# A change to a kernel

A Trainium2 kernel in raw Bass. Each change is traced through the code before it is run; then its result is given, and at the end why.

## The inputs

The reference program's inputs, by name, type and shape:

~~~text
x: float32 [8, 256, 128]
ctx_1024: float32 [8, 256, 128]
L0_attn_W_qkv: float32 [384, 128]
L0_attn_b_qkv: float32 [384]
L0_attn_W_out: float32 [128, 128]
L0_attn_b_out: float32 [128]
L0_xattn_Wq: float32 [128, 128]
L0_xattn_bq: float32 [128]
L0_xattn_Wk: float32 [128, 128]
L0_xattn_bk: float32 [128]
L0_xattn_Wv: float32 [128, 128]
L0_xattn_bv: float32 [128]
L0_ffn_scores: float32 [512, 8]
L0_ffn_expert_weights: float32 [512, 2]
L0_ffn_top_experts: int32 [512, 2]
L0_ffn_w1: float32 [128, 1024]
L0_ffn_w2: float32 [1024, 128]
L1_attn_W_qkv: float32 [384, 128]
L1_attn_b_qkv: float32 [384]
L1_xattn_Wq: float32 [128, 128]
L1_xattn_bq: float32 [128]
L1_xattn_Wk: float32 [128, 128]
L1_xattn_bk: float32 [128]
L1_xattn_Wv: float32 [128, 128]
L1_xattn_bv: float32 [128]
L1_xattn_Wo: float32 [128, 128]
L1_xattn_bo: float32 [128]
L1_ffn_routing_token: float32 [128]
L1_ffn_gamma_l: float32 [128]
L1_ffn_w1_l: float32 [64, 128]
L1_ffn_b1_l: float32 [64]
L1_ffn_w2_l: float32 [128, 64]
L1_ffn_b2_l: float32 [128]
L1_ffn_gamma_h: float32 [128]
L1_ffn_w1_h: float32 [512, 128]
L1_ffn_b1_h: float32 [512]
L1_ffn_w2_h: float32 [128, 512]
L1_ffn_b2_h: float32 [128]
~~~

## The kernel

This version passes the check below. Parts that the changes do not touch are left out, as marked.

~~~python
import concourse.bass as bass
from concourse import mybir
from contextlib import ExitStack
import numpy as np
fp32 = mybir.dt.float32
bf16 = mybir.dt.bfloat16
int32 = mybir.dt.int32
ALU = mybir.AluOpType
ACT = mybir.ActivationFunctionType
AX = mybir.AxisListType
B, S, D = 8, 256, 128
P = 128
NT = S // P
# ... lines 14 to 43 left out
FIRST = (0, 1, B)
AHEAD = 2
AHEAD_C = 3
SELF = (0, 2)
def build(nc, t):
    ctx = ExitStack()
    with ctx:
# ... lines 51 to 56 left out
        x_all = sb("x_all", [P, B * NT, D])
# ... lines 58 to 112 left out
        z_mv = sb("z_mv", [P, B, NT, 2])
# ... lines 114 to 116 left out
        xr_scale = sb("xr_scale", [P, B, NT])
        xr = sb("xr", [P, 2, NT, D])
# ... lines 119 to 163 left out
        stats_ready, mv_ready, rstd_step, rstd_ready, xn_ready = (
            sem("stats_ready"), sem("mv_ready"), sem("rstd_step"), sem("rstd_ready"), sem("xn_ready"))
        xnT_psum, xnT_ready, qk_psum, qk_ready = sem("xnT_psum"), sem("xnT_ready"), sem("qk_psum"), sem("qk_ready")
# ... lines 167 to 179 left out
        probT_psum, probT_ready, o1_psum, inv1_ready, x_mid = (
            sem("probT_psum"), sem("probT_ready"), sem("o1_psum"), sem("inv1_ready"), sem("x_mid"))
# ... lines 182 to 185 left out
        d_in, d_folded, s_tok_ready, z_stats_ready, z_mv_ready, s_raw_ready, rn_step, rn_ready = (
            sem("d_in"), sem("d_folded"), sem("s_tok_ready"), sem("z_stats_ready"), sem("z_mv_ready"), sem("s_raw_ready"), sem("rn_step"), sem("rn_ready"))
        mask_ready, others_psum, rank_ready, rank_psum = sem("mask_ready"), sem("others_psum"), sem("rank_ready"), sem("rank_psum")
        xr_ready, xrT_psum, xrT_ready = sem("xr_ready"), sem("xrT_psum"), sem("xrT_ready")
# ... lines 190 to 206 left out
        def prepared(i, lo):
            if lo == 0 and i + 3 < B + AHEAD:
                return i + 3
            if lo == B and lo + AHEAD_C <= i + 3 < lo + B:
                return item(i + 3)
            return None
        def v_count(n):
            return n + 1 if n < B else max(B, n + 1 - B)
        def in_middle(n):
            return B + AHEAD <= n < 3 * B + AHEAD_C
# ... lines 217 to 219 left out
        def at(lo, first, second):
            return second if lo else first
        def steps_of(lo):
            return range(-3, B) if lo == 0 else range(B - 1, 2 * B)
        def item(m):
            return m if m < B else m + 2 * B
# ... lines 226 to 229 left out
        def last_tiles(b):
            return tiles(3 * B + b)
# ... lines 232 to 250 left out
        def split(eng, m):
            n, u = m, m % 2
            eng.wait_ge(qk_ready, 2 * item(m) + 2)
            if m >= 1:
                eng.wait_ge(parts_ready, m)
            if m >= 2:
                wait_stacked(eng, m - 2)
            eng.tensor_copy(parts[:, u, :, 0, :], qkf[:, u]).then_inc(part1_ready, 1)
            eng.wait_ge(part1_ready, n + 1)
            eng.tensor_tensor(rest[:, :, :], qkf[:, u], parts[:, u, :, 0, :], ALU.subtract).then_inc(rest_ready, 1)
            eng.tensor_tensor(parts[:, u, :, 1, :], qkf[:, u], parts[:, u, :, 0, :], ALU.subtract).then_inc(rest_ready, 1)
            eng.wait_ge(rest_ready, 2 * n + 2)
            eng.tensor_tensor(parts[:, u, :, 2, :], rest[:, :, :], parts[:, u, :, 1, :], ALU.subtract).then_inc(parts_ready, 1)
            eng.wait_ge(parts_ready, n + 1)
        @block.sync
        def _(sp):
            def load_x(c):
                tiles = slice(4 * c, 4 * c + 4)
                sp.dma_start(x_all[:, tiles, :], t["x"].rearrange("b (t p) d -> p (b t) d", p=P)[:, tiles, :]).then_inc(x_in[c], 16)
# ... lines 270 to 319 left out
            for c in range(4):
                sp.wait_ge(x_final, 4 * c + 4)
                two = slice(last_tiles(2 * c).start, last_tiles(2 * c + 1).stop)
                sp.dma_start(t["out"].rearrange("b (t p) d -> p (b t) d", p=P)[:, two, :], x_all[:, two, :]).then_inc(out_done[c], 16)
# ... lines 324 to 326 left out
        def _(pool):
# ... lines 328 to 341 left out
            def rstd_step_(n):
                u = n % 2
                pool.wait_ge(mv_ready, NT * (n + 1))
                pool.tensor_scalar(rstd[:, u, :], mv[:, u, :, 1], EPS, None, ALU.add).then_inc(rstd_step, 1)
                pool.wait_ge(rstd_step, n + 1)
                pool.tensor_tensor(rstd[:, u, :], rstd[:, u, :], minus_half[:, 0:NT], ALU.pow).then_inc(rstd_ready, 1)
            def add_bias(m):
                n = item(m)
# ... lines 350 to 352 left out
                x2 = x_all[:, tiles(n), :]
                pool.tensor_tensor(x2, x2, b_vo[:, l, 1:2, :].broadcast_to([P, NT, D]), ALU.add).then_inc(biased, 1)
            def load_first_keys():
                pool.wait_ge(parts_ready, 1)
                for r, (jq, jk) in enumerate(TERMS):
                    pool.dma_start(stack[r::DH, 0, 1], parts[:, 0, 1, jk, :]).then_inc(first_keys, 16)
            def v_ctx_bias(b):
                if b == 0:
                    pool.wait_ge(b_rest_in, 16)
                pool.wait_ge(kv_copied, 2 * b + 2)
                pool.tensor_tensor(v_ctx[:, b], v_ctx[:, b], b_vo[:, 1, 0:1, :].broadcast_to([P, NT, D]), ALU.add).then_inc(v_ctx_ready, 1)
            def mask_of_ranks():
                pool.memset(rank_mask[:, :, :], 0.0).then_inc(mask_ready, 1)
                pool.wait_ge(mask_ready, 1)
                for k in range(NT):
                    pool.affine_select(out=rank_mask[:, k, :], in_=rank_mask[:, k, :], compare_op=ALU.is_ge, fill=JUST_BELOW,
                                       base=-k * P, pattern=[[1, S]], channel_multiplier=-1).then_inc(mask_ready, 1)
                    pool.wait_ge(mask_ready, 2 * k + 2)
                    pool.affine_select(out=rank_mask[:, k, :], in_=rank_mask[:, k, :], compare_op=ALU.not_equal, fill=NEVER_ABOVE,
                                       base=-k * P, pattern=[[1, S]], channel_multiplier=-1).then_inc(mask_ready, 1)
            def z_norms(b):
                pool.wait_ge(z_mv_ready, NT * (b + 1))
                rs, rn, var = z_rstd[:, b, :], rnorm[:, b, :], z_mv[:, b, :, 1]
                if b == B - 1:
                    pool.wait_ge(var_ready, 1)
                else:
                    pool.tensor_scalar(rs, var, EPS, None, ALU.add).then_inc(rn_step, 1)
                    pool.wait_ge(rn_step, 6 * b + 1)
                pool.tensor_tensor(rs, rs, minus_half[:, 0:NT], ALU.pow).then_inc(rn_step, 2 if b == B - 1 else 1)
                pool.wait_ge(rn_step, 6 * b + 2)
                pool.wait_ge(s_raw_ready, NT * (b + 1))
                pool.tensor_tensor(s_tok[:, b, :], s_raw[:, b, :], rs, ALU.mult).then_inc(s_tok_ready, 1)
                pool.tensor_tensor(rn, var, rs, ALU.mult).then_inc(rn_step, 1)
                pool.wait_ge(rn_step, 6 * b + 3)
                pool.tensor_tensor(rn, rn, rs, ALU.mult).then_inc(rn_step, 1)
                pool.wait_ge(rn_step, 6 * b + 4)
                pool.tensor_scalar(rn, rn, float(D), 1e-24, ALU.mult, ALU.max).then_inc(rn_step, 1)
                pool.wait_ge(rn_step, 6 * b + 5)
                pool.tensor_tensor(rn, rn, minus_half[:, 0:NT], ALU.pow).then_inc(rn_step, 1)
                pool.wait_ge(rn_step, 6 * b + 6)
                pool.tensor_tensor(xr_scale[:, b, :], rn, rs, ALU.mult).then_inc(rn_ready, 1)
            def heavy_bias_parts():
                pool.wait_ge(x_mid, 2 * B)
                pool.wait_ge(d_in, 96)
                bias = d_b2[0:3, 0, :]
                pool.memset(bias_rows, 0.0).then_inc(bias_step, 1)
                pool.memset(three_ones, 0.0).then_inc(bias_step, 1)
                pool.tensor_copy(bias_parts[0], bias).then_inc(bias_step, 1)
                pool.wait_ge(bias_step, 3)
                pool.memset(three_ones[0:3, :], 1.0).then_inc(bias_step, 1)
                pool.tensor_tensor(bias_rest, bias, bias_parts[0], ALU.subtract).then_inc(bias_step, 1)
# ... lines 404 to 412 stand in the diff
                i.then_inc(xr_ready, 1)
            def f_rstd_step():
                pool.wait_ge(f_mv_ready, FT)
                pool.tensor_scalar(f_rstd[:, :], f_mv[:, :, 1], EPS, None, ALU.add).then_inc(f_rstd_ready, 1)
                pool.wait_ge(f_rstd_ready, 1)
                pool.tensor_tensor(f_rstd[:, :], f_rstd[:, :], minus_half[:, :], ALU.pow).then_inc(f_rstd_ready, 1)
            for lo in MANY:
                if lo == B:
                    mask_of_ranks()
                    for n in range(B, 3 * B + AHEAD_C):
                        rstd_step_(n)
                        if n == B + 6:
                            f_rstd_step()
                for n in range(lo, lo + B):
                    if n == 0:
                        rstd_step_(0)
                        rstd_step_(1)
# ... lines 430 to 451 stand in the diff
                pool.tensor_tensor(x2, x2, light_copied(b), ALU.add).then_inc(light_added, 1)
        @block.scalar
        def _(act):
            def exps(n, h):
                c = H * n + h
                act.wait_ge(s2_psum, c + 1)
                if c >= 8:
                    act.wait_ge(pv_psum, c // G - 1)
                act.activation(probT[:, c % 8], s2_ps[c % 2][:, :, :], ACT.Exp, scale=DH ** -0.5).then_inc(exp_ready, 1)
            def xnT_copy(n):
                bank = pv_ps[0] if in_middle(n) else prep_ps
                act.wait_ge(xnT_psum, n + 1)
                if n >= 2:
                    if (n - 2) // B == 1:
                        act.wait_ge(qk_psum, n - 1)
                    else:
                        act.wait_ge(v_psum, v_count(n - 2))
                act.activation(xnT[:, n % 2, :], bank[:, 0, :], ACT.Copy).then_inc(xnT_ready, 1)
            def qk_copy(n):
                act.wait_ge(qk_psum, n + 1)
                if n >= 2:
                    if B <= n - 2 < 3 * B:
                        act.wait_ge(sc_psum, n - 2 - B + 1)
                    else:
                        act.wait_ge(parts_ready, many(n - 2) + 1)
                if n == 0:
                    act.wait_ge(w_in, 48)
                for a in range(1 if n // B == 1 else 2):
                    act.activation(qkf[:, n % 2, a, :], prep_ps[:, a, :], ACT.Identity,
                                   bias=b_qkv[:, n // B, a:a + 1]).then_inc(qk_ready, 2 if n // B == 1 else 1)
            def kv_copy(b):
                act.wait_ge(kv_psum, b + 1)
                act.activation(k_ctx[:, S * b:S * b + S], s2_ps[b % 2][:, 0, :], ACT.Identity,
                               bias=b_qkv[:, 1, 1:2]).then_inc(kv_copied, 1)
                act.activation(v_ctx[:, b].rearrange("p t d -> p (t d)"), s2_ps[b % 2][:, 1, :], ACT.Copy).then_inc(kv_copied, 1)
            def max_copy(n, hf):
                act.wait_ge(maxT_psum, 2 * n + hf + 1)
                if n >= 2:
                    act.wait_ge(max_in[(n - 2) % 3][hf], 16 * ((n - 2) // 3 + 1))
                act.activation(maxrow[:, n % 2, hf, :], prep_bf[0:DH, 0, 0:S], ACT.Copy).then_inc(maxT_ready, 1)
            def place_max(n, hf):
                u, s3 = n % 2, n % 3
                act.wait_ge(maxT_ready, 2 * n + hf + 1)
                act.dma_start(max_rows(s3, 0)[:, HP // 2 * hf:HP // 2 * (hf + 1), :], maxrow[:, u, hf, :]).then_inc(max_in[s3][hf], 16)
            def u_copy(n):
                act.wait_ge(pv_psum, NG * n + NG)
                if n >= 2:
                    act.wait_ge(u_psum, n - 1)
                act.activation(uT[:, n % 2], pv_ps[0][:, :, :], ACT.Copy).then_inc(uT_ready, 1)
            def v_copy(m):
                n = item(m)
# ... lines 503 to 514 left out
            def xrT_copy(b):
                act.wait_ge(xrT_psum, b + 1)
# ... lines 517 to 545 left out
            def f_xnT_copy():
                act.wait_ge(f_xnT_psum, 1)
                act.activation(f_xnT[:, :], prep_ps[:, :, :].rearrange("p t q -> p (t q)"), ACT.Copy).then_inc(f_xnT_ready, 1)
            def expert_gelus(first, end):
                for f in range(first, end):
                    act.wait_ge(f_h_psum, f + 1)
                    act.activation(f_hT[:, f, :], s2_ps[f % 2][:, :, :].rearrange("p t q -> p (t q)"),
                                   ACT.Gelu_apprx_tanh).then_inc(f_h_ready, 1)
            def load_ctx(part):
                half = slice(part * B * S // 2, (part + 1) * B * S // 2)
                act.dma_start(ctxT[:, half], t["ctxT"][:, half]).then_inc(ctx_in[part], 16)
            act.wait_ge(x_in[0], 16)
            load_ctx(0)
            load_ctx(1)
            for lo in MANY:
                if lo == B:
                    for i in range(B, 3 * B + 1):
                        expert = i == FFN_STEP
                        if expert:
                            probT_copy(i - 1)
                            softmax_exps(i)
                            f_xnT_copy()
                            expert_gelus(0, 4)
                            for n in ahead(i, 1):
                                qk_copy(n)
                            expert_gelus(4, 6)
                            for n in ahead(i, 2):
                                xnT_copy(n)
                            expert_gelus(6, NF)
                        else:
                            if B <= i - 1 < 3 * B:
                                probT_copy(i - 1)
                            if i == B:
                                u_copy(B - 1)
                            for n in ahead(i, 1):
                                qk_copy(n)
                            if i < 3 * B:
                                softmax_exps(i)
                            for n in ahead(i, 2):
                                xnT_copy(n)
                            if i == B:
                                oT_copy(B - 1)
                kv_done = 0 if lo == 0 else B
                for i in steps_of(lo):
                    x = prepared(i, lo)
                    for h in range(H):
                        if has(i, lo):
                            exps(i, h)
                        if h == 1 and has(i - 1, lo):
                            u_copy(i - 1)
                        if h == 3 and has(i, lo):
# ... lines 597 to 608 stand in the diff
                        if h == 11 and has(i + 1, lo):
                            max_copy(i + 1, 0)
                        if h == 12 and has(i + 1, lo):
                            place_max(i + 1, 0)
                        if h == 11 and has(i - 1, lo):
                            oT_copy(i - 1)
                        if h == 15 and x is not None and has(i + 3, lo):
                            v_copy(i + 3)
                        if h == 0 and lo == B and has(i - 3, lo):
                            xrT_copy(i - 3 - B)
            def shift_exp(j):
                act.wait_ge(shifted_ready, j + 1)
                act.activation(e_row[:, :], shifted[:, :], ACT.Exp).then_inc(e_ready, 1)
            def load_exp(j):
                act.activation(negbias_raw[0:B, 0, j:j + 1], minus_half[0:B, 0:1], ACT.Exp)
            def branch_copy(b):
                act.wait_ge(d_y_psum, 2 * b + 1)
                act.activation(heavy[:, NT * b:NT * b + NT, :], heavy_bank(b), ACT.Copy).then_inc(heavy_copied, 1)
                act.wait_ge(d_y_psum, 2 * b + 2)
                if b in ADDED:
                    if ADDED.index(b) >= 2:
                        act.wait_ge(light_added, ADDED.index(b) - 1)
                    act.activation(light_copied(b), light_bank(b), ACT.Copy).then_inc(light_done, 1)
                else:
                    act.activation(x_all[:, last_tiles(b), :], light_bank(b), ACT.Copy).then_inc(light_done, 1)
            def hiddens(q, chunks):
                for f in chunks:
                    hidden(q, f)
            act.wait_ge(d_in, 96)
            hiddens(0, (0, 1))
            xrT_copy(B - 3)
            hiddens(0, (2,))
            oT_copy(2 * B - 1)
            hiddens(0, (3, 4))
            load_exp(0)
            shift_exp(0)
            xrT_copy(B - 2)
            hiddens(1, (0, 1))
            branch_copy(0)
            branch_copy(1)
            xrT_copy(B - 1)
            hiddens(1, (2, 3, 4))
            branch_copy(2)
            load_exp(1)
            shift_exp(1)
            branch_copy(3)
            hiddens(2, range(NC))
            hiddens(3, range(NC))
            for b in range(B // 2, B):
                branch_copy(b)
        @block.vector
        def _(dve):
# ... lines 661 to 666 left out
            def ln_stats(n):
                u, l = n % 2, n // B
                if l == 0 and n % 2 == 0:
                    dve.wait_ge(x_in[n // 2], 16)
                if l == 1:
                    dve.wait_ge(x_ready, n - B + 1)
                if l == 2:
                    dve.wait_ge(x_mid, batch(n) + 1)
                    if batch(n) < FT // NT:
                        dve.wait_ge(f_x, FT)
                if l == 3:
                    dve.wait_ge(x_mid, n - 2 * B + 1)
                for k in range(NT):
                    dve.bn_stats(stats[:, u, k, :], x_all[:, tiles(n).start + k, :]).then_inc(stats_ready, 1)
                for k in range(NT):
                    dve.wait_ge(stats_ready, NT * n + k + 1)
                    dve.bn_aggr(mv[:, u, k, :], stats[:, u, k, :]).then_inc(mv_ready, 1)
            def ln_apply(n):
# ... lines 685 to 688 left out
                for k in range(NT):
                    i = dve.tensor_scalar(xn[:, u, k, :], x_all[:, tiles(n).start + k, :], mv[:, u, k, 0:1], rstd[:, u, k:k + 1],
                                          ALU.subtract, ALU.mult)
                    if k == NT - 1:
                        i.then_inc(xn_ready, 1)
            def v_copy_ahead(m):
                n = item(m)
# ... lines 696 to 711 left out
            def normalise(n):
# ... lines 713 to 719 left out
                dve.tensor_tensor(o_tok[:, u].rearrange("p t (j s d) -> p (t j) s d", s=2, d=DH),
                                  strips[:, :, 0:2 * UW].rearrange("p j (s e) -> p j s e", e=UW)[:, :, :, 0:DH],
                                  den_inv[:, :, :].unsqueeze(3).broadcast_to([P, H, 2, DH]), ALU.mult).then_inc(o_ready, 1)
            def residual(n):
                dve.wait_ge(y_psum, n + 1)
                dve.wait_ge(biased, n + 1)
                x2 = x_all[:, tiles(item(n)), :]
# ... lines 727 to 735 left out
            def softmax_bias(n):
# ... lines 737 to 749 left out
                    dve.tensor_reduce(negbias_raw[:, r % 2, :], sc[:, :, :], axis=AX.X, op=ALU.max,
                                      negate=True).then_inc(negmax1_ready, 2)
                dve.wait_ge(negmax1_ready, 2 * (r + 1))
                if r >= 2:
                    dve.wait_ge(prob_ready, NT * (r - 1))
                dve.tensor_scalar(negbias[:, r % 2, :], negbias_raw[:, r % 2, :], D ** -0.5, None,
                                  ALU.mult).then_inc(bias_ready, 1)
            def residual_one(n):
                r, first = n - B, tiles(n).start
                dve.wait_ge(prob_ready, NT * (r + 1))
                dve.reciprocal(den_inv1[:, r % 2, :], den[:, r % 2, :]).then_inc(inv1_ready, 1)
                dve.wait_ge(inv1_ready, r + 1)
                dve.wait_ge(o1_psum, r + 1)
                for k in range(NT):
                    i = dve.scalar_tensor_tensor(out=x_all[:, first + k, :], in0=out_ps[:, k * D:(k + 1) * D],
                                                 scalar=den_inv1[:, r % 2, k:k + 1], in1=x_all[:, first + k, :],
                                                 op0=ALU.mult, op1=ALU.add)
                i.then_inc(x_mid, 1)
            def f_norm_stats():
                dve.wait_ge(x_mid, FT // NT)
                for k in range(FT):
                    dve.bn_stats(f_stats[:, k, :], x_all[:, k, :]).then_inc(f_stats_ready, 1)
                dve.wait_ge(f_stats_ready, FT)
                for k in range(FT):
                    dve.bn_aggr(f_mv[:, k, :], f_stats[:, k, :]).then_inc(f_mv_ready, 1)
            def f_apply():
                dve.wait_ge(f_rstd_ready, 2)
                for k in range(FT):
                    dve.tensor_scalar(f_xn[:, k, :], x_all[:, k, :], f_mv[:, k, 0:1], f_rstd[:, k:k + 1],
                                      ALU.subtract, ALU.mult).then_inc(f_xn_ready, 1)
                dve.wait_ge(f_in, 48)
                dve.tensor_tensor(f_wsum[:, :], f_ew[:, :, 0], f_ew[:, :, 1], ALU.add).then_inc(f_wsum_ready, 1)
            def f_residual(k):
                if k == 0:
                    dve.wait_ge(f_wsum_ready, 1)
                dve.wait_ge(f_y_psum, k + 1)
                dve.scalar_tensor_tensor(out=x_all[:, k, :], in0=out_ps[:, S:S + D], scalar=f_wsum[:, k:k + 1],
                                         in1=x_all[:, k, :], op0=ALU.mult, op1=ALU.add).then_inc(f_x, 1)
            def z_norm_stats(b):
                dve.wait_ge(x_ready, B + b + 1)
                for k in range(NT):
                    dve.bn_stats(z_stats[:, b % 2, k, :], x_all[:, last_tiles(b).start + k, :]).then_inc(z_stats_ready, 1)
                for k in range(NT):
                    dve.wait_ge(z_stats_ready, NT * b + k + 1)
                    dve.bn_aggr(z_mv[:, b, k, :], z_stats[:, b % 2, k, :]).then_inc(z_mv_ready, 1)
            def z_route(b):
                if b == 0:
                    dve.wait_ge(d_in, 96)
                dve.wait_ge(z_mv_ready, NT * (b + 1))
                for k in range(NT):
                    c = NT * b + k
                    if c >= 1:
# ... lines 802 to 815 stand in the diff
                dve.wait_ge(others_psum, b + 1)
                for k in tiles:
                    c = NT * b + k
                    if c >= 1:
                        dve.wait_ge(rank_ready, c)
                    dve.scalar_tensor_tensor(out=rank_junk[:, :], in0=s1_ps[2][:, 0, :], scalar=s_tok[:, b, k:k + 1], in1=rank_mask[:, k, :],
                                             op0=ALU.subtract, op1=ALU.is_gt, accum_out=rank[:, k, b:b + 1]).then_inc(rank_ready, 1)
            def fold_gamma():
                dve.wait_ge(d_in, 96)
                dve.tensor_scalar(d_w1[:, 0:NC - 1, :], d_w1[:, 0:NC - 1, :], gamma[:, 0:1], D ** 0.5, ALU.mult, ALU.mult).then_inc(d_folded, 1)
                dve.tensor_scalar(d_w1[:, NC - 1, :], d_w1[:, NC - 1, :], gamma[:, 1:2], D ** 0.5, ALU.mult, ALU.mult).then_inc(d_folded, 1)
                dve.memset(d_b1[LIGHT:LIGHT + 1, NC - 1:NC], UNIT).then_inc(d_folded, 1)
                dve.tensor_scalar(d_w2[LIGHT:LIGHT + 1, NC - 1, :], d_b2[LIGHT:LIGHT + 1, 1, :], 1.0 / UNIT, None, ALU.mult).then_inc(d_folded, 1)
                dve.memset(ones[:, :], 1.0).then_inc(s_row_ready, 1)
                dve.memset(k_inv[:, :], 1.0 / KEFF).then_inc(s_row_ready, 1)
                dve.memset(level[:, 0:1], S / KEFF * float(np.exp(LEVEL0))).then_inc(chain, 1)
            for lo in MANY:
                if lo == B:
                    fold_gamma()
                    for i in range(B, 3 * B + 1):
                        if i == B:
                            normalise(B - 1)
                        if B <= i < 3 * B:
                            softmax_bias(i)
                        for n in ahead(i, 3):
                            ln_stats(n)
                        if B <= i - 1 < 3 * B:
                            residual_one(i - 1)
                        if 0 < i - FFN_STEP <= FT:
                            f_residual(i - FFN_STEP - 1)
                        for n in ahead(i, 1):
                            if 2 * B <= n < 3 * B:
                                v_copy_one(n)
                            elif n >= 3 * B:
                                if many(n) in FIRST:
                                    split(dve, many(n))
                                v_copy_ahead(many(n))
                        for n in ahead(i, 3):
                            ln_apply(n)
                        if i == B:
                            residual(B - 1)
                        if i == B + 3:
                            f_norm_stats()
                        if i == B + 4:
                            f_apply()
                for i in steps_of(lo):
# ... lines 862 to 874 stand in the diff
                        if h == 3 and i == -3:
                            prepare_v_aug(slice(2, 4), 2)
                        if h == 4 and has(i - 1, lo):
                            normalise(i - 1)
                        if (i, h) == (-3, 9):
                            split(dve, 0)
                            fold_bias(0)
                        if (i, h) == (-2, 9):
                            split(dve, 1)
                        if (i, h) == (B - 1, 9) and lo == 0:
                            fold_bias(1)
                        if h == 15 and has(i - 1, lo):
                            residual(i - 1)
                        if lo == B and has(i - 2, lo):
                            if h == 3:
# ... lines 890 to 897 stand in the diff
                dve.wait_ge(pv_psum, NG * 2 * B)
                dve.wait_ge(u_psum, 2 * B - 2)
                dve.tensor_copy(uT[:, 1], pv_ps[0][:, :, :]).then_inc(uT_ready, 1)
            def z_var():
                dve.wait_ge(z_mv_ready, NT * B)
                dve.tensor_scalar(z_rstd[:, B - 1, :], z_mv[:, B - 1, :, 1], EPS, None, ALU.add).then_inc(var_ready, 1)
            z_norm_stats(B - 2)
            u_copy_last()
            z_route(B - 2)
            normalise(2 * B - 1)
            ranks(RANKED)
            residual(2 * B - 1)
            z_norm_stats(B - 1)
            z_var()
            z_route(B - 1)
            ranks(B - 2)
            dve.wait_ge(s_row_psum, 1)
            dve.tensor_copy(s_row[:, :], pv_ps[0][0:B, 0, :]).then_inc(s_row_ready, 1)
            dve.wait_ge(s_row_ready, 3)
            dve.tensor_reduce(shift[:, :], s_row[:, :], axis=AX.X, op=ALU.max).then_inc(s_row_ready, 1)
            dve.wait_ge(s_row_ready, 4)
            dve.tensor_scalar(shift[:, :], shift[:, :], 0.0, -LEVEL0, ALU.min, ALU.add).then_inc(s_row_ready, 1)
            dve.wait_ge(s_row_ready, 5)
            def reshift():
                dve.tensor_scalar(shifted[:, :], s_row[:, :], shift[:, 0:1], TOP, ALU.subtract, ALU.min).then_inc(shifted_ready, 1)
            reshift()
            ranks(B - 1, (0,))
            steps = 0
            for j, count in enumerate(BLOCKS):
                dve.wait_ge(e_ready, j + 1)
                for k in range(count):
                    a = steps % 2
                    dve.wait_ge(chain, steps + 2 * j + 1)
                    dve.scalar_tensor_tensor(out=min_junk[:, :], in0=e_row[:, :], scalar=level[:, a:a + 1], in1=k_inv[:, :],
                                             op0=ALU.min, op1=ALU.mult, accum_out=level[:, 1 - a:2 - a]).then_inc(chain, 1)
                    steps += 1
                a = steps % 2
                if j == len(BLOCKS) - 1:
                    break
                bits = level[:, a:a + 1].bitcast(int32)
                dve.wait_ge(chain, steps + 2 * j + 1)
                dve.tensor_scalar(exponent[:, :], bits, 23, None, ALU.logical_shift_right).then_inc(shift_step, 1)
                dve.tensor_scalar(bits, bits, 0x7FFFFF, 0x3F800000, ALU.bitwise_and, ALU.bitwise_or).then_inc(chain, 1)
                dve.wait_ge(shift_step, 3 * j + 1)
                dve.tensor_scalar(expo_f[:, :], exponent[:, :], LN2, -127 * LN2 - LEVEL0, ALU.mult, ALU.add).then_inc(shift_step, 1)
                dve.wait_ge(shift_step, 3 * j + 2)
                dve.tensor_tensor(shift[:, :], shift[:, :], expo_f[:, :], ALU.add).then_inc(shift_step, 1)
                dve.wait_ge(shift_step, 3 * j + 3)
                reshift()
                dve.wait_ge(chain, steps + 2 * j + 2)
                dve.tensor_scalar(level[:, a:a + 1], level[:, a:a + 1], float(np.exp(LEVEL0)), None, ALU.mult).then_inc(chain, 1)
# ... lines 949 to 953 left out
            dve.scalar_tensor_tensor(out=at_one[:, :], in0=e_row[:, :], scalar=last_level, in1=ones[:, :], op0=ALU.is_ge,
                                     op1=ALU.mult, accum_out=n_at_one[:, :]).then_inc(pick_step, 1)
            dve.reciprocal(inv_level[:, :], last_level).then_inc(score_step, 1)
            dve.wait_ge(pick_step, 2)
            dve.tensor_tensor_scan(out=place[:, :], data0=ones[:, :], data1=at_one[:, :], initial=0.0, op0=ALU.mult,
# ... lines 959 to 961 left out
            dve.tensor_scalar(score[:, :], e_row[:, :], inv_level[:, :], 1.0, ALU.mult, ALU.min).then_inc(score_step, 1)
            dve.wait_ge(pick_step, 4)
            dve.scalar_tensor_tensor(out=at_one[:, :], in0=place[:, :], scalar=float(TOPK), in1=at_one[:, :], op0=ALU.is_le,
                                     op1=ALU.mult).then_inc(pick_step, 1)
            dve.wait_ge(score_step, 2)
            dve.tensor_scalar(weight[:, :], score[:, :], -1.0, 1.0, ALU.mult, ALU.add).then_inc(score_step, 1)
            dve.wait_ge(pick_step, 5)
            dve.scalar_tensor_tensor(out=at_one[:, :], in0=highest[:, :], scalar=n_at_one[:, :], in1=at_one[:, :], op0=ALU.mult,
# ... lines 970 to 974 left out
            dve.tensor_tensor(weight[:, :], at_one[:, :], weight[:, :], ALU.mult).then_inc(weight_ready, 1)
# ... lines 976 to 978 left out
            for b in range(B):
                for k in range(NT):
# ... lines 981 to 987 left out
                    x1 = x_all[:, last_tiles(b).start + k, :]
                    dve.scalar_tensor_tensor(out=x1, in0=heavy[:, c, :], scalar=w_tok[:, k, b:b + 1], in1=x1,
                                             op0=ALU.mult, op1=ALU.add).then_inc(x_final, 1)
        @block.tensor
        def _(pe):
# ... lines 993 to 996 left out
            def xn_transpose(n):
                u = n % 2
                bank = pv_ps[0] if in_middle(n) else prep_ps
                pe.wait_ge(xn_ready, n + 1)
                for k in range(NT):
                    i = pe.transpose(bank[:, 0, k * P:(k + 1) * P], xn[:, u, k, :], ident[:, :])
                i.then_inc(xnT_psum, 1)
            def qk_project(n):
                u, l = n % 2, n // B
                pe.wait_ge(xnT_ready, n + 1)
# ... lines 1007 to 1077 left out
            def weighted_sum(n, g):
                pe.wait_ge(exp_ready, H * n + G * (g + 1))
                if g == 0:
                    pe.wait_ge(v_ready, v_count(item(n)))
# ... lines 1082 to 1105 left out
            def xr_transpose(b):
                pe.wait_ge(xr_ready, b + 1)
                for k in range(NT):
                    i = pe.transpose(prep_ps[:, 0, k * P:(k + 1) * P], xr[:, b % 2, k, :], ident[:, :])
                i.then_inc(xrT_psum, 1)
            def out_project(n):
                pe.wait_ge(oT_ready, n + 1)
                for k in range(NT):
                    i = pe.matmul(out_ps[:, k * D:(k + 1) * D], oT[:, n % 2, k * P:(k + 1) * P], w_att[:, item(n) // B, 3, :],
# ... lines 1115 to 1199 left out
            for lo in MANY:
                if lo == B:
                    for i in range(B, 3 * B + 1):
# ... lines 1203 to 1228 left out
                        for n in ahead(i, 2):
                            pe.wait_ge(xnT_ready, n)
                            if i >= 3 * B - 4:
                                stay_busy(pv_ps[0], 4)
                            xn_transpose(n)
                        if i == B:
                            pe.wait_ge(exp_ready, H * B)
                        if expert:
                            expert_up(6)
                            expert_up(7)
                        if 0 < i - FFN_STEP <= FT:
                            expert_down(i - FFN_STEP - 1, i - 1)
                        if B <= i - 1 < 3 * B:
                            weighted_sum_one(i - 1)
                        for n in ahead(i, 1):
                            if n >= 2 * B:
                                pe.wait_ge(v_ready, v_count(n - 1))
                                v_project(n)
                        if expert:
                            pe.wait_ge(f_h_ready, NF)
                        stay_busy(s1_ps[2], BUSY_M.get(i, 0))
                        if B <= i < 3 * B:
                            prob_transpose(i)
                        if i == B:
                            o_transpose(B - 1)
                            out_project(B - 1)
                    pe.wait_ge(prob_ready, NT * 2 * B)
                    pe.wait_ge(v_ready, v_count(3 * B + AHEAD_C - 1))
                prep_free = (qk_ready, 2 * (3 * B + AHEAD_C)) if lo else None
                kv_done = 0 if lo == 0 else B
                for i in steps_of(lo):
                    x = prepared(i, lo)
                    if i == B:
                        pe.wait_ge(probT_ready, 2 * B)
                        pe.wait_ge(xnT_ready, 3 * B + AHEAD_C)
                        pe.wait_ge(v_ready, v_count(3 * B + AHEAD_C - 1))
                        pe.wait_ge(x_mid, 2 * B)
                    if x == B:
                        pe.wait_ge(w_rest_in, 16)
                    for h in range(H):
                        if (i, h) == (0, 0):
                            pe.wait_ge(kv_copied, 2 * B)
                        stay_busy(pv_ps[0], BUSY.get((lo, i, h), 0))
                        both_scores(i, h, has(i, lo), has(i + 1, lo))
                        if i == 2 * B - 1 and h % 3 == 2:
                            spread_scores(h // 3)
                        if i == 2 * B - 1 and h in (4, 9):
                            pe.wait_ge(d_folded, 4)
                            pe.wait_ge(xrT_ready, 2)
                            up(0, (h // 9,))
                        if h == 1 and has(i - 1, lo):
                            weighted_sum(i - 1, 3)
                        if h == 3 and has(i, lo):
                            if prep_free:
                                pe.wait_ge(*prep_free)
                            max_transpose(i, 1)
# ... lines 1285 to 1298 stand in the diff
                            fold_matmul(0)
                        if (i, h) == (B - 1, 7) and lo == 0:
                            pe.wait_ge(*prep_free)
                            fold_matmul(1)
                            prep_free = (bias_folded, 2)
                        if h == 11 and has(i - 1, lo):
                            o_transpose(i - 1)
                        if h == 10 and has(i + 1, lo):
                            if prep_free:
                                pe.wait_ge(*prep_free)
                            max_transpose(i + 1, 0)
                            prep_free = (maxT_ready, 2 * (i + 1) + 1)
                        for _ in range(KV_AT.get(i, ()).count(h)):
                            kv_project(kv_done)
                            kv_done += 1
                        if h == 14 and x is not None and x // B != 1:
                            if prep_free:
                                pe.wait_ge(*prep_free)
                            v_project(x)
                            prep_free = (v_ready, v_count(x))
                        if h == 15 and has(i - 1, lo):
                            out_project(i - 1)
                        if h == 15 and lo == B and has(i - 2, lo) and i - 2 < lo + B - 1:
                            if prep_free:
                                pe.wait_ge(*prep_free)
                            xr_transpose(i - 2 - B)
                            prep_free = (xrT_ready, i - 2 - B + 1)
            def weight_transpose():
                pe.wait_ge(weight_ready, 1)
                for k in range(NT):
                    i = pe.transpose(pv_ps[1][:, 0, k * B:(k + 1) * B], weight[:, k * P:(k + 1) * P], ident[0:B, 0:B])
                i.then_inc(w_psum, 1)
            def down(bs):
                for b in bs:
                    q, e = b // 2, b % 2
                    pe.wait_ge(d_h_ready, NC * (q + 1))
                    if b >= 2:
                        pe.wait_ge(light_done, b - 1)
                        pe.wait_ge(heavy_copied, b - 1)
                    toks = [slice((NT * e + k) * P, (NT * e + k + 1) * P) for k in range(NT)]
                    pe.matmul(heavy_bank(b), three_ones, bias_rows.unsqueeze(1).broadcast_to([P, NT, D]), start=True, stop=False)
                    for k in range(NT):
                        for f in range(NC - 1):
                            i = pe.matmul(heavy_bank(b)[:, k, :], d_hT[:, q % 2, f, toks[k]], d_w2[:, f, :],
                                          start=False, stop=(f == NC - 2 and k == NT - 1))
                    i.then_inc(d_y_psum, 1)
                    for k in range(NT):
                        if b not in ADDED:
                            pe.matmul(light_bank(b)[:, k, :], ident[:, :], x_all[:, last_tiles(b).start + k, :], start=True, stop=False)
                        i = pe.matmul(light_bank(b)[:, k, :], d_hT[:, q % 2, NC - 1, toks[k]], d_w2[:, NC - 1, :],
                                      start=(b in ADDED), stop=True)
                    i.then_inc(d_y_psum, 1)
# ... lines 1351 to 1430 left out
~~~

## The check

Each version is built for the chip and then run in the instruction-level simulator with its race detector on. The run must end, and the outputs must be finite and agree with the reference within bounds. A version can fail by a data race, a semaphore race, a deadlock, NaN or inf, wrong values, a read of memory that it has not written, or a refusal by the build. The simulator fills memory that was never written with NaN and refuses most reads of bytes that still belong to an earlier tile.

## Change 1, to the kernel above

~~~diff
--- before.py
+++ after.py
@@ -404,9 +404,10 @@
                 pool.tensor_tensor(bias_parts[1], bias, bias_parts[0], ALU.subtract).then_inc(bias_step, 1)
                 pool.wait_ge(bias_step, 6)
                 pool.tensor_tensor(bias_parts[2], bias_rest, bias_parts[1], ALU.subtract).then_inc(bias_step, 1)
-            def xr_late(b):
+            def xr_apply(b):
                 pool.wait_ge(rn_ready, b + 1)
-                pool.wait_ge(xrT_psum, b - 1)
+                if b >= 2:
+                    pool.wait_ge(xrT_psum, b - 1)
                 for k in range(NT):
                     i = pool.tensor_scalar(xr[:, b % 2, k, :], x_all[:, last_tiles(b).start + k, :], z_mv[:, b, k, 0:1], xr_scale[:, b, k:k + 1],
                                            ALU.subtract, ALU.mult)
@@ -430,22 +431,25 @@
                         clear_stack(1)
                         clear_stack(2)
                         load_first_keys()
-                    elif 2 <= n < B or n >= B + AHEAD_C:
+                    elif 2 <= n < B or n == B + AHEAD_C:
                         rstd_step_(item(n))
                     add_bias(n)
                     if lo == B and n >= lo + 5:
                         z_norms(n - lo - 5)
+                    if lo == B and lo + AHEAD_C <= n < lo + B - 1:
+                        rstd_step_(item(n + 1))
+                    if lo == B and n >= lo + 5:
+                        xr_apply(n - lo - 5)
+                    if n not in FIRST:
+                        split(pool, n)
                     if lo == B and n == lo + 5:
                         heavy_bias_parts()
-                    if n not in FIRST:
-                        split(pool, n)
                     if lo == 0 and B // 2 > n - 3 >= 0:
                         v_ctx_bias(2 * (n - 3))
                         v_ctx_bias(2 * (n - 3) + 1)
             for b in range(3, B):
                 z_norms(b)
-                if b >= B - 2:
-                    xr_late(b)
+                xr_apply(b)
             for c, b in enumerate(ADDED):
                 pool.wait_ge(light_done, b + 1)
                 x2 = x_all[:, last_tiles(b), :]
@@ -597,12 +601,12 @@
                             max_copy(i, 1)
                         if h == 4 and has(i, lo):
                             place_max(i, 1)
-                        if h == 3 and x is not None:
+                        if h == at(lo, 3, 5) and x is not None:
                             xnT_copy(x)
                         for _ in range(KV_AT.get(i, ()).count(h)):
                             kv_copy(kv_done)
                             kv_done += 1
-                        if h == 7 and x is not None:
+                        if h == at(lo, 7, 8) and x is not None:
                             qk_copy(x)
                         if (i, h) == (-3, 7):
                             value_biases()
@@ -802,14 +806,6 @@
                         dve.wait_ge(s_raw_ready, c)
                     dve.scalar_tensor_tensor(out=s_junk[:, :], in0=x_all[:, last_tiles(b).start + k, :], scalar=z_mv[:, b, k, 0:1], in1=route[:, :],
                                              op0=ALU.subtract, op1=ALU.mult, accum_out=s_raw[:, b, k:k + 1]).then_inc(s_raw_ready, 1)
-            def xr_apply(b):
-                dve.wait_ge(rn_ready, b + 1)
-                if b >= 2:
-                    dve.wait_ge(xrT_psum, b - 1)
-                for k in range(NT):
-                    i = dve.tensor_scalar(xr[:, b % 2, k, :], x_all[:, last_tiles(b).start + k, :], z_mv[:, b, k, 0:1], xr_scale[:, b, k:k + 1],
-                                          ALU.subtract, ALU.mult)
-                i.then_inc(xr_ready, 1)
             def ranks(b, tiles=range(NT)):
                 if b == 0:
                     dve.wait_ge(mask_ready, 2 * NT + 1)
@@ -862,13 +858,15 @@
                     x = prepared(i, lo)
                     for h in range(H):
                         ln = x if lo else i + 3
-                        if h == at(lo, 0, 1) and ln is not None and ln != 1:
+                        if lo == B and h == 10 and prepared(i + 1, lo):
+                            ln_stats(prepared(i + 1, lo))
+                        if (lo == 0 and h == 0 or (i, h) == (B, 1)) and ln is not None and ln != 1:
                             ln_stats(ln)
                             if ln == 0:
                                 ln_stats(1)
                         if has(i + 1, lo):
                             row_max(i + 1, h)
-                        if h == 2 and ln is not None and ln != 1:
+                        if h == at(lo, 2, 3) and ln is not None and ln != 1:
                             ln_apply(ln)
                             if ln == 0:
                                 ln_apply(1)
@@ -890,8 +888,6 @@
                                 z_norm_stats(i - 2 - B)
                             if h == 7:
                                 z_route(i - 2 - B)
-                            if h == 12:
-                                xr_apply(i - 2 - B)
                         if i == 2 * B - 1 and h % 3 == 2:
                             ranks(h // 3)
             def u_copy_last():
@@ -1285,14 +1281,19 @@
                             prep_free = (maxT_ready, 2 * i + 2)
                         if h == 3 and has(i - 1, lo):
                             u_transpose(i - 1)
-                        if h == 4 and x is not None:
+                        if lo == 0 and h == 4 and x is not None:
                             if prep_free:
                                 pe.wait_ge(*prep_free)
                             xn_transpose(x)
                             prep_free = (xnT_ready, x + 1)
                         if h % G == 1 and h >= G and has(i, lo):
                             weighted_sum(i, h // G - 1)
-                        if h == 7 and x is not None:
+                        if lo == B and h == 5 and x is not None:
+                            if prep_free:
+                                pe.wait_ge(*prep_free)
+                            xn_transpose(x)
+                            prep_free = (xnT_ready, x + 1)
+                        if h == at(lo, 7, 8) and x is not None:
                             qk_project(x)
                             prep_free = (qk_ready, 2 * (x + 1))
                         if (i, h) == (-3, 7):
~~~

### Trace

1. The hunks in order.
- Pool: `xr_late` becomes `xr_apply`, and its `xrT_psum` wait is guarded by `b >= 2`.
- Pool main loop: `rstd_step_` for items after the first is moved behind `z_norms`. `xr_apply(0..2)` joins the loop, and `split` goes ahead of `heavy_bias_parts`. The tail calls `xr_apply` for every b from 3. Semaphores: `mv_ready`, `rstd_ready`, `rn_ready`, `xr_ready`, `parts_ready`.
- Scalar: for lo == B, `xnT_copy` moves to h 5 and `qk_copy` to h 8 (`prep_ps`, `xnT`, `qkf`).
- Vector: the old `xr_apply` definition is removed. `ln_stats` moves to h 10 of the preceding step, plus (B, 1), and `ln_apply` moves to h 3 (`stats`, `mv`, `xn`). The h 12 call of `xr_apply` is removed.
- Tensor: for lo == B, `xn_transpose` moves to h 5 and `qk_project` to h 8, both in `prep_ps`.

2. Pool `rstd_step_` sequence. B = 8 and AHEAD_C = 3, and `item(m)` adds 16 from m = 8 on. The middle loop does n = 8..26. In the main loop `n == B + AHEAD_C` gives item(11) = 27 at n = 11. Then `lo + AHEAD_C <= n < lo + B - 1` gives n = 11..14, which are items 28, 29, 30 and 31. Each item appears once and in rising order, so `rstd_step >= n + 1` still counts correctly on Pool's side.

3. Does Pool reach each value before PE needs it? `xr_transpose(0)` stands at PE step 10, h 15, and waits for `xr_ready` 1. Pool supplies it at n = 13, after `z_norms(0)` and `rstd_step_(30)`. `z_norms(0)` needs `z_route(0)`, which is at DVE (10, 7), and `rstd_step_(30)` needs `mv_ready` 62 from DVE (10, 10). Both precede (10, 15). `xr_apply(2)` waits for `xrT_psum` 1, which that transpose gives. `split(13)` comes after `xr_apply(0)`, while its keys are first scored in step 12. `split(15)` follows `z_route(2)` at (12, 7), and its keys are needed in step 14. The printed lines show no cycle. The waits of `add_bias` at 350 to 352 are left out.

4. PE and ACT order. For x = 27 at i = 8, PE runs max_transpose (h 3), xn_transpose (h 5), qk_project (h 8), max_transpose (h 10). ACT runs max_copy (h 3), xnT_copy (h 5), qk_copy (h 8), max_copy (h 11). Each PE write to `prep_ps` carries `pe.wait_ge(*prep_free)`, and `prep_free` is updated in the same order. The bank handover agrees between the engines.

5. Now DVE `ln_stats`, by hand. The new line is `if lo == B and h == 10 and prepared(i + 1, lo): ln_stats(prepared(i + 1, lo))`. The loop is `for i in steps_of(lo)`, and for lo = 8 `steps_of` is `range(B - 1, 2 * B)`, that is 7..15.
- i = 7: `prepared(8, 8)` tests 11 <= 11 < 16, true, and returns item(11) = 27. So `ln_stats(27)` is issued at (7, 10).
- i = 8, h = 1: `(i, h) == (B, 1)` holds and `ln = x = prepared(8, 8)` = 27. So `ln_stats(27)` is issued again.
- i = 8, h = 10: `prepared(9, 8)` = 28, so `ln_stats(28)`. Then i = 9 gives 29, i = 10 gives 30, i = 11 gives 31, and i = 12 gives None because 16 < 16 is false.
Is the first call suppressed by anything? There is no guard on i = 7, the value 27 is truthy, and the other line has no memory of the first. Item 27 is therefore normalised twice.

6. Consequences in the counts. After items 0..26, `stats_ready` and `mv_ready` stand at 54. The first `ln_stats(27)` takes both to 56. Pool waits `pool.wait_ge(mv_ready, NT * (n + 1))` = 56, then reads `mv[:, 1, :, 1]` in `tensor_scalar`. The second call runs `bn_aggr(mv[:, 1, k, :], ...)`, which writes the same bytes. Its waits are `x_mid` 12 and `stats_ready` 55 and 56, all already met, and none is on `rstd_step` or `rstd_ready`. Nothing between (7, 10) and (8, 1) in the printed DVE code makes it wait for Pool's read of item 27. The read and the write are unordered.

7. Is there also a race inside DVE? The second call writes `stats[:, 1, k, :]` again, and its `bn_aggr` waits for 55 and 56, values reached earlier. The aggregation is thus not held for the fresh `bn_stats`. The Trainium skill's VectorE page says that a same-engine read-after-write is not made safe by the DRAIN; here the kernel orders it with a semaphore wait. That wait exists in the text but no longer does its work.

8. Later items carry the surplus. Before `ln_stats(28)` both counters are 58. Its `bn_aggr` waits for 57 and 58, already met, so it does not wait for its own `bn_stats`. Pool's `rstd_step_(28)` waits for `mv_ready` 58, already met, and may read `mv[:, 0]` before item 28's statistics are there, while DVE writes it. The same happens for 29, 30 and 31. Surplus increments cannot leave a threshold unmet, so this does not hang.

9. Remaining places. `ln_apply(28)` at (9, 3) precedes `ln_stats(30)` at (10, 10), which is the next user of slot 0. `xr_apply` on Pool uses SBUF operands only (`xr`, `x_all`, `z_mv`, `xr_scale`). It waits for `rn_ready` b + 1, incremented on the write of `xr_scale`, and PE waits for `xr_ready`. The slot's earlier reader is covered by `xrT_psum` b - 1. No removed DVE name is still called in the printed code.

10. Weighing. The doubled `ln_stats(27)` is present on every schedule. It leaves `mv` written by DVE and read by Pool with no order, and voids the statistics waits from there on. Stale values could follow, but the unordered access comes first. A semaphore race is less likely, as one engine raises each of these counters in order. The forecast is a data race on `stats` or `mv`.

Verdict before the run: it fails with a data race (chance of passing: 4 in 100).

### Result

The version failed with a data race.

~~~text
RaceCondition: Single-core race (core 0)
READ(stats_sb) without proper synchronization with prior op WRITE(stats_sb) which is DVE instruction #494, but this READ is only synchronized with DVE instructions through #490.
Prior Instruction I-3346 : DVE BNStats wait:S[x_mid]>=12 out=[dt.float32@stats_sb_set+12:[[24, 128], [1, 6]]] in=[dt.float32@x_all_sb_set+1280:[[2048, 128], [1, 128]]]  update:S[stats_ready]++1
Current Instruction I-3349 : DVE BNStatsAggregate wait:S[stats_ready]>=55 out=[dt.float32@mv_sb_set+4:[[8, 128], [1, 2]]] in=[dt.float32@stats_sb_set+12:[[24, 128], [1, 6]]]  update:S[mv_ready]++1
~~~

## Trying a fix

Steps 5 and 7 found it: I-3346 is the second `ln_stats(27)`'s `bn_stats` (DVE #494), and I-3349's `stats_ready` 55 was already met; the read is synchronized with DVE only through #490. The repair must leave one call; keeping (8, 1) preserves its earlier place.

~~~diff
--- before.py
+++ after.py
@@ -859,5 +859,5 @@
                     for h in range(H):
                         ln = x if lo else i + 3
-                        if lo == B and h == 10 and prepared(i + 1, lo):
+                        if lo == B and i >= B and h == 10 and prepared(i + 1, lo):
                             ln_stats(prepared(i + 1, lo))
                         if (lo == 0 and h == 0 or (i, h) == (B, 1)) and ln is not None and ln != 1:
~~~

Item 27 now gets its statistics only at (8, 1), and items 28 to 31 at h 10 of steps 8 to 11. `stats_ready` and `mv_ready` therefore reach 56 with item 27, so the later thresholds count the right writes. The patch adds no wait or storage. The remaining risk is a second fault among Pool's moved work, especially in the waits of `add_bias` that are left out; the printed order shows no cycle. Chance of passing: 88 in 100.

The patched version passed the check.

The run bears out the cause and the forecast: with one call for item 27 the check passes, and no second fault appeared; the patched version was not run on a chip. The patch cures the fault without adding a wait. It gives up only the advance of item 27 from (8, 1) to (7, 10); items 28 to 31 keep theirs. No other printed line repeats the slip.

## Why change 1 failed

The rule comes from the skill's VectorE page: the DRAIN does not make a same-engine read-after-write safe. The kernel orders this one with a semaphore. Its cumulative threshold gives that order only while each item raises the counter by the amount that the thresholds count, here `NT`. Before the change, item 27's single call at (8, 1) protected these lines.

A chip would likely be harmed (not run): from item 28 on, Pool's `mv_ready` wait no longer proves that `mv` is written, so Pool may read an older item's variance. `bn_aggr` is no longer held for its own statistics either, but another Vector instruction stands between each `bn_stats` and its `bn_aggr`, and in the case that the VectorE page measured one such instruction removed the stale read. The reported pair itself rewrites item 27's statistics with the same values.

The trace in hindsight. The forecast was right. Step 4 is false in one detail: the call of `qk_project(x)` carries no `pe.wait_ge(*prep_free)`. It is `qk_project`'s own wait for `xnT_ready` n + 1 that holds it, the same condition, so the bank handover still agrees. Step 3 takes `mv_ready` 62 from DVE (10, 10), but with the surplus of step 8 the counter reaches 62 at (9, 10); its order still holds, and in the patched version 62 does come from (10, 10). Step 5's "normalised twice" should say that the statistics are taken twice, since `ln_apply(27)` is issued once. Step 5 decided the case, and step 7 named the reported pair. Step 10 left `stats` or `mv` open; the message settles `stats`. The `mv` race with Pool in steps 6 and 8 is not shown by the run, and the patched version does not have it, since the first call and its surplus increments are gone. Step 3 noted that the waits of `add_bias` are left out; the verdict did not rest on them.

To carry over. When a software-pipelined call is moved one step ahead, list the item each call site issues at the first steps, and check that the prologue site does not repeat one. A repeated item lets later waits on its cumulative counters pass too early, unless their thresholds count the repeat.
